# Pool's wait for the parameter loads, and a new order of the edge-numbering and parameter work in the Vector engine's pipelined step

A Trainium2 kernel in raw Bass, reviewed for correctness before it was run.

## The reference

~~~python
import numpy as np
import jax
import jax.numpy as jnp
def _softmax(x, axis=-1):
    return jax.nn.softmax(x, axis=axis)
def _gelu(x):
    return jax.nn.gelu(x, approximate=True)
def _silu(x):
    return jax.nn.silu(x)
def _sigmoid(x):
    return jax.nn.sigmoid(x)
def _layernorm(x, axis=-1, eps=1e-05):
    m = jnp.mean(x, axis=axis, keepdims=True)
    v = jnp.var(x, axis=axis, keepdims=True)
    return (x - m) / jnp.sqrt(v + eps)
def _scatter_add(tgt, idx, src, axis=0):
    return tgt.at[idx].add(src)
def _segment_sum(src, seg, n):
    return jax.ops.segment_sum(src, seg, n)
kernel_name = 'mk_adj_preln_d1_adj_r2_330335'
def setup_inputs(seed: int=0):
    np.random.seed(seed)
    _w = jnp.asarray
    def _rec_inputs():
        import jax
        import jax.numpy as jnp
        _gk = jax.random.key(seed)
        x = -0.003407 + 1.001 * jax.random.normal(jax.random.fold_in(_gk, 1), (64, 128, 128), jnp.float32)
        _a = jax.random.bernoulli(jax.random.fold_in(_gk, 2), 0.015625, (64, 128, 128))
        _a = jnp.logical_or(_a, jnp.swapaxes(_a, -1, -2))
        _a = jnp.logical_or(_a, jnp.eye(128, dtype=bool))
        _af = _a.astype(jnp.float32)
        _af = _af * jax.random.uniform(jax.random.fold_in(_gk, 3), (64, 128, 128), jnp.float32, 0.05, 1)
        adj = _af
        return (x, adj)
    x, adj = _rec_inputs()
    def _L0_gnn_setup():
        import jax, jax.numpy as jnp
        import numpy as np
        B, S, H, HID = (1, 512, 128, 128)
        LN_EPS = 1e-05
        def _layernorm(y, gamma, beta):
            mu = jnp.mean(y, axis=-1, keepdims=True)
            var = jnp.mean(jnp.square(y - mu), axis=-1, keepdims=True)
            return (y - mu) * jax.lax.rsqrt(var + LN_EPS) * gamma + beta
        key = jax.random.key(seed)
        ks = jax.random.split(key, 8)
        x = jax.random.normal(ks[0], (B, S, H), dtype=jnp.float32)
        adj = jax.random.uniform(ks[1], (B, S, S), dtype=jnp.float32)
        W1 = jax.random.normal(ks[2], (2 * H, HID), dtype=jnp.float32) / np.sqrt(2 * H)
        b1 = jnp.zeros((HID,), dtype=jnp.float32)
        W2 = jax.random.normal(ks[3], (HID, HID), dtype=jnp.float32) / np.sqrt(HID)
        b2 = jnp.zeros((HID,), dtype=jnp.float32)
        gamma = jnp.ones((HID,), dtype=jnp.float32)
        beta = jnp.zeros((HID,), dtype=jnp.float32)
        return {'x': x, 'adj': adj, 'W1': W1, 'b1': b1, 'W2': W2, 'b2': b2, 'gamma': gamma, 'beta': beta}
    _L0_gnn_all = _L0_gnn_setup()
    _L0_gnn_in = {k: v for k, v in _L0_gnn_all.items() if k in ('W1', 'b1', 'W2', 'b2', 'gamma', 'beta')}
    del _L0_gnn_all
    return {'x': x, 'adj': adj, 'L0_gnn_W1': _L0_gnn_in['W1'], 'L0_gnn_b1': _L0_gnn_in['b1'], 'L0_gnn_W2': _L0_gnn_in['W2'], 'L0_gnn_b2': _L0_gnn_in['b2'], 'L0_gnn_gamma': _L0_gnn_in['gamma'], 'L0_gnn_beta': _L0_gnn_in['beta']}
def reference(x, adj, L0_gnn_W1, L0_gnn_b1, L0_gnn_W2, L0_gnn_b2, L0_gnn_gamma, L0_gnn_beta):
    import jax
    import jax.numpy as jnp
    def _L0_gnn_ref(x, adj, W1, b1, W2, b2, gamma, beta):
        import jax, jax.numpy as jnp
        import numpy as np
        B, S, H, HID = (1, 512, 128, 128)
        LN_EPS = 1e-05
        def _layernorm(y, gamma, beta):
            mu = jnp.mean(y, axis=-1, keepdims=True)
            var = jnp.mean(jnp.square(y - mu), axis=-1, keepdims=True)
            return (y - mu) * jax.lax.rsqrt(var + LN_EPS) * gamma + beta
        hi = jnp.einsum('bsh,hk->bsk', x, W1[:H])
        hj = jnp.einsum('bsh,hk->bsk', x, W1[H:])
        h = jax.nn.relu(hi[:, :, None, :] + hj[:, None, :, :] + b1)
        y = jnp.einsum('bijk,kl->bijl', h, W2) + b2
        y = _layernorm(y, gamma, beta)
        out = jnp.einsum('bij,bijh->bih', adj, y)
        return out
    h = jnp.maximum(_layernorm(x, axis=-1), 0.0)
    x = x + _L0_gnn_ref(h, adj, L0_gnn_W1, L0_gnn_b1, L0_gnn_W2, L0_gnn_b2, L0_gnn_gamma, L0_gnn_beta)
    return x
_drawn_inputs = setup_inputs
def setup_inputs(seed=0):
    import zlib
    import numpy as np
    out = dict(_drawn_inputs(seed))
    spreads = {'L0_gnn_b1': (0.0, 0.1),
     'L0_gnn_b2': (0.0, 0.1),
     'L0_gnn_gamma': (1.0, 0.2),
     'L0_gnn_beta': (0.0, 0.1)}
    factors = {}
    for name, (base, spread) in spreads.items():
        noise = np.random.default_rng([zlib.crc32(name.encode()), seed]).standard_normal(out[name].shape)
        drawn = base * np.exp(spread * noise) if base else spread * noise
        out[name] = jnp.asarray(drawn.astype(out[name].dtype))
    for name, factor in factors.items():
        out[name] = (out[name] * factor).astype(out[name].dtype)
    return out
~~~

## The kernel before

This version failed with a data race:

~~~text
RaceCondition: Single-core race (core 0)
READ(beta_all) without proper synchronization with prior op WRITE(beta_all) that updates params_in to 112, but this READ only waited on params_in >= 0. The prior op is SDMA packets on HWDGE queue of SP (qSPDynamicHW) engines 0,1,2,3,4,5,6,7,8,9,10,11,12,13,14,15 (#8 on engine 0).
Prior Instruction I-60 :  SP DMACopy out=[dt.float32@beta_all_set:[[128, 128], [1, 128]]] in=[dt.float32@in_L0_gnn_beta_set:[[0, 128], [1, 128]]] queue=qSPDynamicHW mode=Copy oob_is_err=True cce_op=AluOpType.bypass single_packet=False ant_dge_precooked=True  update:S[params_in]+=16
Current Instruction I-280 :  PL TensorTensor wait:S[x_in0]>=16 out=[dt.float32@beta_x_set:[[128, 128], [1, 128]]] in=[dt.float32@beta_all_set:[[128, 128], [1, 128]], dt.float32@degree_g0_set:[[4, 128], [0, 128]]] op=AluOpType.mult  update:S[beta_done]++1
~~~

~~~python
import concourse.bass as bass
from concourse import mybir
from contextlib import ExitStack
def gnn_layer(nc, x, adj, w1, b1, w2, b2, gamma, beta, out):
    F32, F32R, F16, BF16, I32 = (mybir.dt.float32, mybir.dt.float32r, mybir.dt.float16,
                                 mybir.dt.bfloat16, mybir.dt.int32)
    ALU, ACT, AX = mybir.AluOpType, mybir.ActivationFunctionType, mybir.AxisListType
    BATCHES, NODES, FEAT = x.shape
    P = 128
    CHUNKS = 6
    EDGES = CHUNKS * P
    HALF = EDGES // 2
    WINDOWS = -(-NODES * NODES // EDGES)
    GB = 4
    GROUPS = BATCHES // GB
    BODY = 2 * GB
    HEAD = 2 * GB
    LOOPED = BATCHES - HEAD - BODY
    EPS = 1e-05
    assert NODES == P and FEAT == P and LOOPED % BODY == 0
    x_d = x.rearrange("b n f -> n b f")
    adj_d = adj.rearrange("b n m -> n b m")
    out_d = out.rearrange("b n f -> n b f")
    ctx = ExitStack()
    with ctx:
        def sb(name, shape, dt=F32):
            return ctx.enter_context(nc.sbuf_tensor(name, shape, dt))
        def pb(name, shape, dt=F32):
            return ctx.enter_context(nc.psum_tensor(name, shape, dt))
        def sem(name):
            return ctx.enter_context(nc.semaphore(name))
        ident = sb("ident", [P, P])
        before = sb("before", [P, P], BF16)
        upto = sb("upto", [P, P], BF16)
        minus_half = sb("minus_half", [P, CHUNKS])
        eps_x = sb("eps_x", [P, GB])
        eps_z = sb("eps_z", [P, CHUNKS])
        tri = sb("tri", [P, P])
        ones = sb("ones", [P, P], BF16)
        ones_f = sb("ones_f", [P, P])
        position = sb("position", [P, EDGES], F16)
        number = sb("number", [P, EDGES], F16)
        number_col = sb("number_col", [P, CHUNKS])
        restart = sb("restart", [P, GB * P], BF16)
        w1_sb = sb("w1_sb", [P, 2 * P])
        b1_col = sb("b1_col", [P, 1])
        w2_in = sb("w2_in", [P, P])
        w2_c = sb("w2_c", [P, P])
        b2_all = sb("b2_all", [P, P])
        b2_c = sb("b2_c", [P, P])
        b2_part = sb("b2_part", [P, 3, P], BF16)
        b2_rest = sb("b2_rest", [P, 2, P])
        b2_rows = sb("b2_rows", [P, 3, P], BF16)
        b2_k = sb("b2_k", [P, P], BF16)
        mean_w = sb("mean_w", [P, 2])
        gamma_all = sb("gamma_all", [P, P])
        gamma_s = sb("gamma_s", [P, P])
        beta_all = sb("beta_all", [P, P])
        window = sb("window", [P, 1])
        most = sb("most", [P, GB])
        most_1 = sb("most_1", [P, 1])
        most_i = sb("most_i", [P, 1], I32)
        x_g = [sb(f"x_g{i}", [P, GB, P]) for i in range(2)]
        adj_g = [sb(f"adj_g{i}", [P, GB, P]) for i in range(2)]
        res_g = [sb(f"res_g{i}", [P, GB, P]) for i in range(2)]
        out_g = [sb(f"out_g{i}", [P, GB, P]) for i in range(2)]
        edge_g = [sb(f"edge_g{i}", [P, GB * P], BF16) for i in range(2)]
        rank_g = [sb(f"rank_g{i}", [P, GB * P]) for i in range(2)]
        count_g = sb("count_g", [P, GB], BF16)
        bound_g = [sb(f"bound_g{i}", [P, 2 * GB]) for i in range(2)]
        stats_g = sb("stats_g", [P, GB, 6])
        mv_g = [sb(f"mv_g{i}", [P, GB, 2]) for i in range(2)]
        rstd_g = [sb(f"rstd_g{i}", [P, GB]) for i in range(2)]
        degree_g = [sb(f"degree_g{i}", [P, GB]) for i in range(2)]
        r = sb("r", [P, P])
        rT = sb("rT", [P, P])
        numbers = [sb(f"numbers{i}", [P, P], F32R) for i in range(2)]
        past = sb("past", [P, EDGES], F16)
        src_hot = [sb(f"src_hot{i}", [P, EDGES], F32R) for i in range(2)]
        dst_hot = sb("dst_hot", [P, EDGES], F32R)
        proj_hi = [sb(f"proj_hi{i}", [P, 2 * P], F32R) for i in range(2)]
        proj_lo = [sb(f"proj_lo{i}", [P, 2 * P], F32R) for i in range(2)]
        table = [sb(f"table{i}", [P, 4 * P], F32R) for i in range(2)]
        hidden = sb("hidden", [P, EDGES])
        z_sb = [sb(f"z_sb{i}", [P, EDGES]) for i in range(2)]
        square = sb("square", [P, EDGES])
        sumsq = sb("sumsq", [P, CHUNKS])
        rstd = sb("rstd", [P, CHUNKS])
        own = sb("own", [P, EDGES], BF16)
        weight = [sb(f"weight{i}", [P, EDGES]) for i in range(4)]
        scaled = [sb(f"scaled{i}", [P, P]) for i in range(2)]
        xvar = sb("xvar", [P, GB])
        var = sb("var", [P, CHUNKS])
        scratch = sb("scratch", [P, GB])
        beta_x = sb("beta_x", [P, P])
        bankA = pb("bankA", [P, 2, 512])
        bankZ = pb("bankZ", [P, 2, 512])
        bankW = pb("bankW", [P, CHUNKS, 2 * P])
        bankH = pb("bankH", [P, 512])
        edges_ps = bankA[:, :, 0:HALF]
        z_ps = bankZ[:, :, 0:HALF]
        out_ps = bankH[:, 0:P]
        bound_ps = bankH[:, 2 * P:2 * P + 2 * GB]
        xT_ps = bankH[:, 0:P]
        proj_ps = bankH[:, 0:2 * P]
        adjT_ps = bankH[:, 2 * P:3 * P]
        numT_ps = bankH[:, 3 * P:4 * P]
        def halves(t):
            return t.rearrange("p (a n) -> p a n", a=2)
        def chunk(t, k):
            return t[:, k * P:(k + 1) * P]
        def z_chunk(k):
            return bankZ[:, k // 3, (k % 3) * P:(k % 3 + 1) * P]
        r_done = sem("r_done")
        xT_done = sem("xT_done")
        rT_done = sem("rT_done")
        hi_done = sem("hi_done")
        lo_done = sem("lo_done")
        numbers_done = sem("numbers_done")
        past_done = sem("past_done")
        src_done = sem("src_done")
        tableT_done = sem("tableT_done")
        table_done = sem("table_done")
        adj_lo_done = sem("adj_lo_done")
        found_done = sem("found_done")
        dst_done = sem("dst_done")
        pre_done = sem("pre_done")
        hidden_done = sem("hidden_done")
        z_done = [sem(f"z_done{a}") for a in range(2)]
        sumsq_done = sem("sumsq_done")
        z_sb_done = [sem(f"z_sb_done{a}") for a in range(2)]
        var_done = sem("var_done")
        rstd_done = sem("rstd_done")
        rows_done = sem("rows_done")
        own_done = sem("own_done")
        weight_done = sem("weight_done")
        sum_done = sem("sum_done")
        scaled_done = sem("scaled_done")
        beta_done = sem("beta_done")
        base_done = sem("base_done")
        out_done = sem("out_done")
        edge_done = sem("edge_done")
        rank_done = sem("rank_done")
        count_done = sem("count_done")
        boundmm_done = sem("boundmm_done")
        bound_done = sem("bound_done")
        stats_done = sem("stats_done")
        mean_done = sem("mean_done")
        xvar_done = sem("xvar_done")
        xrstd_done = sem("xrstd_done")
        degree_done = sem("degree_done")
        x_in = [sem(f"x_in{i}") for i in range(2)]
        adj_in = [sem(f"adj_in{i}") for i in range(2)]
        res_in = [sem(f"res_in{i}") for i in range(2)]
        stored = [sem(f"stored{i}") for i in range(2)]
        params_in = sem("params_in")
        pool_set = sem("pool_set")
        const_set = sem("const_set")
        window_set = sem("window_set")
        flag_step = sem("flag_step")
        flag_set = sem("flag_set")
        block = ctx.enter_context(nc.Block())
        def reach(eng, s, value):
            if not isinstance(value, int) or value > 0:
                eng.wait_ge(s, value)
        def sweep(eng, step, done):
            for c in range(-3, HEAD):
                step(0, done, c, lambda b: 0 <= b < BATCHES)
            with eng.Fori(0, LOOPED - BODY + 1, BODY) as m:
                for c in range(HEAD, HEAD + BODY):
                    step(m, m + done, c, lambda b: True)
            for c in range(HEAD + LOOPED, BATCHES + GB):
                step(0, done, c, lambda b: 0 <= b < BATCHES)
        def sweeps(eng, make):
            sweep(eng, make(True), 0)
            if make.__name__ == "vector_steps":
                make.flag()
            eng.wait_ge(flag_set, 1)
            edges = eng.value_load(most_i[P - 1:P, 0:1], min_val=0, max_val=NODES * NODES)
            with eng.If(edges > EDGES):
                with eng.Fori(BATCHES, BATCHES * WINDOWS, BATCHES) as done:
                    if make.__name__ == "vector_steps":
                        make.advance(done)
                    sweep(eng, make(False), done)
        def groups_of(v, g):
            return (v // GB if isinstance(v, int) else v * 1 // GB) + g + 1
        def loads_of(v, g):
            return v * (16 // (2 * GB)) + 16 * (g // 2 + 1)
        @block.sync
        def _(sp):
            sp.dma_start(x_g[0][:, :, :], x_d[:, 0:GB, :]).then_inc(x_in[0], 16)
            sp.dma_start(adj_g[0][:, :, :], adj_d[:, 0:GB, :]).then_inc(adj_in[0], 16)
            for dst, src in ((w1_sb[:, 0:P], w1[0:P, :]), (w1_sb[:, P:2 * P], w1[P:2 * P, :]),
                             (b1_col[:, :], b1.rearrange("(k a) -> k a", a=1)), (w2_in[:, :], w2),
                             (b2_all[:, :], b2.partition_broadcast(P)),
                             (gamma_all[:, :], gamma.partition_broadcast(P)),
                             (beta_all[:, :], beta.partition_broadcast(P))):
                sp.dma_start(dst, src).then_inc(params_in, 16)
            def held(value):
                return value if isinstance(value, int) else sp.snap(value)
            def sync_steps(first):
                def step(m, v, c, live):
                    if c % GB == 3 and live(c - 4):
                        g = (c - 4) // GB
                        at = bass.ds(held(m + GB * g), GB)
                        sp.wait_ge(out_done, v + c - 4 + 1)
                        sp.dma_start(out_d[:, at, :], out_g[g % 2][:, :, :]).then_inc(stored[g % 2], 16)
                    g = c // GB + 1
                    if (c % GB == 0 or c == -3 and not first) and live(GB * g):
                        i = g % 2
                        at = bass.ds(held(m + GB * g), GB)
                        used = held(v + GB * (g - 1))
                        if not first:
                            used_out = held(v + GB * (g - 2) + GB)
                            last_store = held(loads_of(v, g) - 16 * GROUPS // 2)
                        if first:
                            reach(sp, base_done, used)
                        reach(sp, r_done, used)
                        reach(sp, tableT_done, used)
                        sp.dma_start(x_g[i][:, :, :], x_d[:, at, :]).then_inc(x_in[i], 16)
                        sp.dma_start(adj_g[i][:, :, :], adj_d[:, at, :]).then_inc(adj_in[i], 16)
                        if not first:
                            sp.wait_ge(stored[i], last_store)
                            sp.wait_ge(out_done, used_out)
                            sp.dma_start(res_g[i][:, :, :], out_d[:, at, :]).then_inc(res_in[i], 16)
                return step
            def all_stored(windows):
                for i in range(2):
                    sp.wait_ge(stored[i], 16 * (GROUPS // 2) * windows)
            sweep(sp, sync_steps(True), 0)
            all_stored(1)
            sp.wait_ge(flag_set, 1)
            edges = sp.value_load(most_i[P - 1:P, 0:1], min_val=0, max_val=NODES * NODES)
            with sp.If(edges > EDGES):
                with sp.Fori(BATCHES, BATCHES * WINDOWS, BATCHES) as done:
                    sweep(sp, sync_steps(False), done)
                all_stored(WINDOWS)
        @block.gpsimd
        def _(pool):
            pool.iota(position[:, :], [[1, EDGES]], base=0, channel_multiplier=0,
                      allow_small_or_imprecise_dtypes=True).then_inc(pool_set, 1)
            pool.iota(number_col[:, :], [[P, CHUNKS]], base=1, channel_multiplier=1,
                      allow_small_or_imprecise_dtypes=True).then_inc(pool_set, 1)
            pool.memset(ones_f[:, :], 1.0).then_inc(pool_set, 1)
            pool.memset(minus_half[:, :], -0.5).then_inc(pool_set, 1)
            pool.memset(eps_x[:, :], EPS).then_inc(pool_set, 1)
            pool.memset(eps_z[:, :], EPS * FEAT).then_inc(pool_set, 1)
            pool.wait_ge(pool_set, 6)
            for dst, op, base in ((ident, ALU.is_equal, 0), (tri, ALU.is_gt, 0)):
                pool.affine_select(out=dst[:, :], in_=ones_f[:, :], compare_op=op, fill=0.0, base=base,
                                   pattern=[[1, P]], channel_multiplier=-1).then_inc(pool_set, 1)
            def pool_steps(first):
                def step(m, v, c, live):
                    b = c
                    if live(b) and first:
                        g, k = b // GB, b % GB
                        pool.wait_ge(degree_done, (m // GB) + g + 1)
                        pool.wait_ge(x_in[g % 2], loads_of(v, g))
                        reach(pool, stored[g % 2], loads_of(v, g - 2))
                        reach(pool, base_done, v + b)
                        pool.tensor_tensor(beta_x[:, :], beta_all[:, :],
                                           degree_g[g % 2][:, k:k + 1].to_broadcast([P, P]),
                                           ALU.mult).then_inc(beta_done, 1)
                        pool.wait_ge(beta_done, v + b + 1)
                        pool.tensor_tensor(out_g[g % 2][:, k, :], x_g[g % 2][:, k, :], beta_x[:, :],
                                           ALU.add).then_inc(base_done, 1)
                    if live(c - 1):
                        b = c - 1
                        pool.wait_ge(sumsq_done, v + b + 1)
                        reach(pool, z_sb_done[1], v + b)
                        pool.tensor_tensor(var[:, :], sumsq[:, :], eps_z[:, :],
                                           ALU.add).then_inc(var_done, 1)
                        pool.wait_ge(var_done, v + b + 1)
                        pool.tensor_tensor(rstd[:, :], var[:, :], minus_half[:, :],
                                           ALU.pow).then_inc(rstd_done, 1)
                    b = c - 3
                    if live(b):
                        g, k = b // GB, b % GB
                        if first:
                            base = out_g[g % 2]
                            pool.wait_ge(base_done, v + b + 1)
                        else:
                            base = res_g[g % 2]
                            pool.wait_ge(res_in[g % 2], loads_of(v, g) - 16 * GROUPS // 2)
                            pool.wait_ge(stored[g % 2], loads_of(v, g - 2))
                        pool.wait_ge(scaled_done, v + b + 1)
                        pool.tensor_tensor(out_g[g % 2][:, k, :], base[:, k, :], scaled[b % 2][:, :],
                                           ALU.add).then_inc(out_done, 1)
                    if c % GB == 2 and live(c + 2):
                        g = (c + 2) // GB
                        pool.wait_ge(mean_done, groups_of(v, g))
                        reach(pool, xrstd_done, groups_of(v, g - 1))
                        pool.tensor_tensor(xvar[:, :], mv_g[g % 2][:, :, 1], eps_x[:, :],
                                           ALU.add).then_inc(xvar_done, 1)
                        pool.wait_ge(xvar_done, groups_of(v, g))
                        pool.tensor_tensor(rstd_g[g % 2][:, :], xvar[:, :], minus_half[:, 0:GB],
                                           ALU.pow).then_inc(xrstd_done, 1)
                return step
            sweeps(pool, pool_steps)
        @block.scalar
        def _(act):
            act.wait_ge(pool_set, 6)
            act.activation(scratch[:, :], eps_x[:, :], ACT.Copy)
            def scalar_steps(first):
                def step(m, v, c, live):
                    if live(c + 1):
                        b = c + 1
                        act.wait_ge(xT_done, v + b + 1)
                        act.activation(rT[:, :], xT_ps, ACT.Copy).then_inc(rT_done, 1)
                    if live(c - 1):
                        b = c - 1
                        reach(act, rstd_done, v + b)
                        for a in range(2):
                            act.wait_ge(z_done[a], v + b + 1)
                            for k in range(3 * a, 3 * a + 3):
                                last = act.activation(chunk(square, k), z_chunk(k), ACT.Square,
                                                      accum_out=sumsq[:, k:k + 1])
                        last.then_inc(sumsq_done, 1)
                    if live(c + 1):
                        b = c + 1
                        g, k = b // GB, b % GB
                        act.wait_ge(tableT_done, v + b + 1)
                        act.wait_ge(xrstd_done, groups_of(v, g))
                        act.activation(proj_hi[b % 2][:, :], proj_ps, ACT.Copy,
                                       scale=rstd_g[g % 2][:, k:k + 1]).then_inc(hi_done, 1)
                        act.activation(table[b % 2][:, 0:2 * P], bankH[:, 2 * P:4 * P], ACT.Copy)\
                           .then_inc(table_done, 1)
                    if live(c):
                        b = c
                        if first and c == 0:
                            act.wait_ge(params_in, 16 * 7)
                        act.wait_ge(pre_done, v + b + 1)
                        act.activation(halves(hidden[:, :]), edges_ps, ACT.Relu, bias=b1_col[:, 0:1])\
                           .then_inc(hidden_done, 1)
                    if live(c - 1):
                        b = c - 1
                        act.wait_ge(rstd_done, v + b + 1)
                        reach(act, sum_done, v + b - 1)
                        for a in range(2):
                            for k in range(3 * a, 3 * a + 3):
                                last = act.activation(chunk(z_sb[b % 2], k), z_chunk(k), ACT.Copy,
                                                      scale=rstd[:, k:k + 1])
                            last.then_inc(z_sb_done[a], 1)
                return step
            sweeps(act, scalar_steps)
        @block.vector
        def _(dve):
            made = [0]
            def then(ins):
                made[0] += 1
                ins.then_inc(window_set, 1)
                dve.wait_ge(window_set, made[0])
            then(dve.memset(restart[:, :], 1.0))
            dve.memset(ones[:, :], 1.0)
            dve.memset(window[:, :], 0.0)
            dve.memset(most[:, :], 0.0)
            for t in table:
                dve.memset(t[:, 3 * P:4 * P].bitcast(F32), 0.0)
            then(dve.memset(restart[:, :].rearrange("p (b n) -> p b n", b=GB)[:, :, 0:1], 0.0))
            dve.wait_ge(pool_set, 8)
            dve.tensor_scalar(number[:, :], position[:, :], 1.0, None, ALU.add)
            dve.tensor_copy(before[:, :], tri[:, :])
            dve.tensor_tensor(upto[:, :], tri[:, :], ident[:, :], ALU.add).then_inc(const_set, 1)
            def parameters():
                dve.wait_ge(params_in, 16 * 7)
                dve.tensor_reduce(mean_w[:, 0:1], w2_in[:, :], AX.X, ALU.add)
                then(dve.tensor_reduce(mean_w[:, 1:2], b2_all[:, :], AX.X, ALU.add))
                then(dve.tensor_scalar(mean_w[:, :], mean_w[:, :], 1.0 / FEAT, None, ALU.mult))
                dve.tensor_scalar(w2_c[:, :], w2_in[:, :], mean_w[:, 0:1], None, ALU.subtract)
                then(dve.tensor_scalar(b2_c[:, :], b2_all[:, :], mean_w[:, 1:2], None, ALU.subtract))
                then(dve.tensor_copy(b2_part[:, 0, :], b2_c[:, :]))
                then(dve.tensor_tensor(b2_rest[:, 0, :], b2_c[:, :], b2_part[:, 0, :], ALU.subtract))
                then(dve.tensor_copy(b2_part[:, 1, :], b2_rest[:, 0, :]))
                then(dve.tensor_tensor(b2_rest[:, 1, :], b2_rest[:, 0, :], b2_part[:, 1, :], ALU.subtract))
                then(dve.tensor_copy(b2_part[:, 2, :], b2_rest[:, 1, :]))
                for n in range(3):
                    last = dve.tensor_scalar(b2_rows[:, n, :], b2_part[:, n, :], ident[:, n:n + 1], None, ALU.mult)
                then(last)
                then(dve.tensor_tensor(b2_rows[:, 0, :], b2_rows[:, 0, :], b2_rows[:, 1, :], ALU.add))
                dve.tensor_tensor(b2_k[:, :], b2_rows[:, 0, :], b2_rows[:, 2, :], ALU.add)
                dve.tensor_scalar(gamma_s[:, :], gamma_all[:, :], float(FEAT) ** 0.5, None, ALU.mult)\
                   .then_inc(const_set, 1)
            def vector_steps(first):
                def step(m, v, c, live):
                    if first and c == 0:
                        parameters()
                    if live(c - 3):
                        b = c - 3
                        dve.wait_ge(sum_done, v + b + 1)
                        reach(dve, out_done, v + b - 1)
                        dve.tensor_tensor(scaled[b % 2][:, :], out_ps, gamma_s[:, :],
                                          ALU.mult).then_inc(scaled_done, 1)
                    if c % GB == 3 and live(c + 1):
                        g = (c + 1) // GB
                        i = g % 2
                        dve.wait_ge(boundmm_done, groups_of(v, g))
                        if first:
                            dve.tensor_tensor(most[:, :], bound_ps[:, GB:2 * GB], most[:, :], ALU.max)\
                               .then_inc(flag_step, 1)
                        dve.tensor_scalar(bound_g[i][:, :], bound_ps, window[:, 0:1], None, ALU.subtract)\
                           .then_inc(bound_done, 1)
                    if live(c):
                        b = c
                        dve.wait_ge(found_done, v + b + 1)
                        dve.tensor_tensor(halves(dst_hot[:, :]), edges_ps, halves(number[:, :]),
                                          ALU.is_equal).then_inc(dst_done, 1)
                    if live(c - 1):
                        b = c - 1
                        dve.wait_ge(own_done, v + b + 1)
                        reach(dve, sum_done, v + b - 3)
                        dve.tensor_tensor(weight[b % 4][:, :].rearrange("p (k n) -> p k n", k=CHUNKS),
                                          bankW[:, :, 0:P],
                                          own[:, :].rearrange("p (k n) -> p k n", k=CHUNKS),
                                          ALU.mult).then_inc(weight_done, 1)
                    if c % GB == 2 and live(c + 2):
                        g = (c + 2) // GB
                        i = g % 2
                        dve.wait_ge(x_in[i], loads_of(v, g))
                        for k in range(GB):
                            last = dve.bn_stats(stats_g[:, k, :], x_g[i][:, k, :])
                        last.then_inc(stats_done, 1)
                    if live(c + 1):
                        b = c + 1
                        g, k = b // GB, b % GB
                        at = slice(k * P, (k + 1) * P)
                        first_edge = bound_g[g % 2][:, k:k + 1]
                        end_edge = bound_g[g % 2][:, GB + k:GB + k + 1]
                        dve.wait_ge(bound_done, groups_of(v, g))
                        dve.scalar_tensor_tensor(numbers[b % 2][:, :], rank_g[g % 2][:, at], first_edge,
                                                 edge_g[g % 2][:, at], ALU.add, ALU.mult)\
                           .then_inc(numbers_done, 1)
                        dve.tensor_scalar(past[:, :], position[:, :], end_edge, None, ALU.is_ge)\
                           .then_inc(past_done, 1)
                        dve.wait_ge(past_done, v + b + 1)
                        dve.scalar_tensor_tensor(src_hot[b % 2][:, :], position[:, :], first_edge,
                                                 past[:, :], ALU.is_ge, ALU.subtract)\
                           .then_inc(src_done, 1)
                    if c % GB == 1 and live(c + 3):
                        g = (c + 3) // GB
                        i = g % 2
                        dve.wait_ge(adj_in[i], loads_of(v, g))
                        dve.tensor_scalar(edge_g[i][:, :], adj_g[i][:, :, :].rearrange("p b n -> p (b n)"),
                                          0.0, None, ALU.not_equal).then_inc(edge_done, 1)
                        dve.wait_ge(edge_done, groups_of(v, g))
                        dve.tensor_tensor_scan(rank_g[i][:, :], restart[:, :], edge_g[i][:, :], 0.0,
                                               ALU.mult, ALU.add).then_inc(rank_done, 1)
                    if c % GB == 2 and live(c + 2):
                        g = (c + 2) // GB
                        i = g % 2
                        dve.wait_ge(stats_done, groups_of(v, g))
                        dve.wait_ge(rank_done, groups_of(v, g))
                        dve.tensor_copy(count_g[:, :], rank_g[i][:, P - 1:GB * P:P]).then_inc(count_done, 1)
                        for k in range(GB):
                            last = dve.bn_aggr(mv_g[i][:, k, :], stats_g[:, k, :])
                        last.then_inc(mean_done, 1)
                    if c % GB == 3 and live(c + 1) and first:
                        g = (c + 1) // GB
                        dve.tensor_reduce(degree_g[g % 2][:, :], adj_g[g % 2][:, :, :], AX.X, ALU.add)\
                           .then_inc(degree_done, 1)
                    if live(c + 1):
                        b = c + 1
                        g, k = b // GB, b % GB
                        dve.wait_ge(table_done, v + b + 1)
                        dve.scalar_tensor_tensor(proj_lo[b % 2][:, :], proj_ps, rstd_g[g % 2][:, k:k + 1],
                                                 proj_hi[b % 2][:, :].bitcast(F32), ALU.mult, ALU.subtract)\
                           .then_inc(lo_done, 1)
                        dve.tensor_tensor(table[b % 2][:, 2 * P:3 * P], adjT_ps,
                                          table[b % 2][:, 0:P].bitcast(F32), ALU.subtract)\
                           .then_inc(adj_lo_done, 1)
                    if live(c + 2):
                        b = c + 2
                        g, k = b // GB, b % GB
                        dve.wait_ge(mean_done, groups_of(v, g))
                        reach(dve, xT_done, v + b)
                        dve.tensor_scalar(r[:, :], x_g[g % 2][:, k, :], mv_g[g % 2][:, k, 0:1], 0.0,
                                          ALU.subtract, ALU.max).then_inc(r_done, 1)
                    if live(c):
                        b = c
                        dve.wait_ge(rows_done, v + b + 1)
                        dve.tensor_tensor(own[:, :].rearrange("p (k n) -> p k n", k=CHUNKS),
                                          bankW[:, :, P:2 * P],
                                          number_col[:, :].unsqueeze(2).to_broadcast([P, CHUNKS, P]),
                                          ALU.is_equal).then_inc(own_done, 1)
                return step
            def flag():
                dve.wait_ge(flag_step, GROUPS)
                dve.tensor_reduce(most_1[:, :], most[:, :], AX.X, ALU.max).then_inc(flag_step, 1)
                dve.wait_ge(flag_step, GROUPS + 1)
                dve.tensor_copy(most_i[:, :], most_1[:, :]).then_inc(flag_set, 1)
            sweep(dve, vector_steps(True), 0)
            flag()
            dve.wait_ge(flag_set, 1)
            edges = dve.value_load(most_i[P - 1:P, 0:1], min_val=0, max_val=NODES * NODES)
            with dve.If(edges > EDGES):
                with dve.Fori(BATCHES, BATCHES * WINDOWS, BATCHES) as done:
                    dve.wait_ge(bound_done, groups_of(done, -1))
                    dve.tensor_scalar(window[:, :], window[:, :], float(EDGES), None, ALU.add)
                    sweep(dve, vector_steps(False), done)
        @block.tensor
        def _(pe):
            pe.wait_ge(const_set, 1)
            def tensor_steps(first):
                def step(m, v, c, live):
                    if live(c):
                        b = c
                        pe.wait_ge(src_done, v + b + 1)
                        pe.wait_ge(numbers_done, v + b + 1)
                        reach(pe, hidden_done, v + b)
                        for a in range(2):
                            last = pe.matmul(bankA[:, a, 0:HALF], numbers[b % 2][:, :],
                                             src_hot[b % 2][:, a * HALF:(a + 1) * HALF], start=True, stop=True)
                        last.then_inc(found_done, 1)
                    for a in range(2):
                        if live(c - 1):
                            b = c - 1
                            if first and b == 0:
                                pe.wait_ge(const_set, 2)
                            pe.wait_ge(hidden_done, v + b + 1)
                            reach(pe, z_sb_done[a], v + b)
                            pe.matmul(bankZ[:, a, 0:HALF].rearrange("p (k n) -> p k n", n=P), ones[:, :],
                                      b2_k[:, :].unsqueeze(1).to_broadcast([P, HALF // P, P]),
                                      start=True, stop=False, skip_group_check=True)
                            for k in range(3 * a, 3 * a + 3):
                                last = pe.matmul(z_chunk(k), chunk(hidden, k), w2_c[:, :],
                                                 start=False, stop=True, skip_group_check=True)
                            last.then_inc(z_done[a], 1)
                        if live(c + 1) and a == 0:
                            b = c + 1
                            pe.wait_ge(r_done, v + b + 1)
                            reach(pe, adj_lo_done, v + b)
                            reach(pe, scaled_done, v + b - 3)
                            if b % GB == 0:
                                pe.wait_ge(bound_done, groups_of(v, b // GB))
                            pe.transpose(xT_ps, r[:, :], ident[:, :]).then_inc(xT_done, 1)
                    if live(c + 1):
                        b = c + 1
                        g, k = b // GB, b % GB
                        if first and b == 0:
                            pe.wait_ge(params_in, 16 * 7)
                        pe.wait_ge(rT_done, v + b + 1)
                        pe.matmul(proj_ps, rT[:, :], w1_sb[:, :], start=True, stop=True)
                        pe.wait_ge(numbers_done, v + b + 1)
                        pe.wait_ge(adj_in[g % 2], loads_of(v, g))
                        pe.transpose(adjT_ps, adj_g[g % 2][:, k, :], ident[:, :])
                        pe.transpose(numT_ps, numbers[b % 2][:, :].bitcast(F32), ident[:, :])\
                          .then_inc(tableT_done, 1)
                    if live(c):
                        b = c
                        pe.wait_ge(dst_done, v + b + 1)
                        pe.wait_ge(lo_done, v + b + 1)
                        for n, (t, at, hot) in enumerate(
                                ((proj_hi, 0, src_hot[b % 2]), (proj_lo, 0, src_hot[b % 2]),
                                 (proj_hi, P, dst_hot), (proj_lo, P, dst_hot))):
                            for a in range(2):
                                last = pe.matmul(bankA[:, a, 0:HALF], t[b % 2][:, at:at + P],
                                                 hot[:, a * HALF:(a + 1) * HALF], start=(n == 0), stop=(n == 3))
                        last.then_inc(pre_done, 1)
                    if live(c):
                        b = c
                        pe.wait_ge(adj_lo_done, v + b + 1)
                        reach(pe, weight_done, v + b)
                        for k in range(CHUNKS):
                            for n in range(2):
                                last = pe.matmul(bankW[:, k, :], chunk(dst_hot, k),
                                                 table[b % 2][:, 2 * n * P:2 * (n + 1) * P],
                                                 start=(n == 0), stop=(n == 1))
                        last.then_inc(rows_done, 1)
                    if c % GB == 2 and live(c + 2):
                        g = (c + 2) // GB
                        pe.wait_ge(count_done, groups_of(v, g))
                        reach(pe, adj_lo_done, v + max(c + 2, 0))
                        reach(pe, scaled_done, v + max(c - 2, 0))
                        pe.matmul(bound_ps[:, 0:GB], before[:, :], count_g[:, :], start=True, stop=True)
                        pe.matmul(bound_ps[:, GB:2 * GB], upto[:, :], count_g[:, :], start=True, stop=True)\
                          .then_inc(boundmm_done, 1)
                    if live(c - 2):
                        b = c - 2
                        reach(pe, adj_lo_done, v + min(b + 4, BATCHES))
                        reach(pe, scaled_done, v + b)
                        pe.wait_ge(weight_done, v + b + 1)
                        pe.wait_ge(z_sb_done[1], v + b + 1)
                        for k in range(CHUNKS):
                            last = pe.matmul(out_ps, chunk(weight[b % 4], k), chunk(z_sb[b % 2], k),
                                             start=(k == 0), stop=(k == CHUNKS - 1))
                        last.then_inc(sum_done, 1)
                return step
            sweeps(pe, tensor_steps)
_INS = ['x', 'adj', 'L0_gnn_W1', 'L0_gnn_b1', 'L0_gnn_W2', 'L0_gnn_b2', 'L0_gnn_gamma', 'L0_gnn_beta']
def kernel(**inputs):
    import numpy as _np
    import concourse.bacc as _bacc
    from concourse import mybir as _mybir
    from concourse.bass_utils import run_bass_kernel_spmd as _run
    nc = _bacc.Bacc("TRN2", target_bir_lowering=False, num_devices=1)
    arrays, args = {}, []
    for name in _INS:
        a = _np.ascontiguousarray(inputs[name])
        arrays[f"in_{name}"] = a
        args.append(nc.dram_tensor(f"in_{name}", a.shape, _mybir.dt.from_np(a.dtype), kind="ExternalInput").ap())
    out = nc.dram_tensor("out", inputs["x"].shape, _mybir.dt.float32, kind="ExternalOutput").ap()
    gnn_layer(nc, *args, out)
    r = _run(nc, [arrays], core_ids=[0])
    return r.results[0]["out"]
~~~

## The change

The change makes the Pool engine wait for all seven parameter loads before it first multiplies `beta_all` by the degrees, which closes the reported race. It also moves the two Vector instructions that produce `numbers` and `past` for the next batch into a helper, `number_edges`. The helper runs at the top of a step, or right after new bounds are formed, so that TensorE gets its transposes' input sooner. The one-time `parameters()` work moves behind the first batches' critical instructions, just before `own`.

~~~diff
--- before.py
+++ after.py
@@ -253,8 +253,10 @@
                 def step(m, v, c, live):
                     b = c
                     if live(b) and first:
                         g, k = b // GB, b % GB
+                        if b == 0:
+                            pool.wait_ge(params_in, 16 * 7)
                         pool.wait_ge(degree_done, (m // GB) + g + 1)
                         pool.wait_ge(x_in[g % 2], loads_of(v, g))
                         reach(pool, stored[g % 2], loads_of(v, g - 2))
                         reach(pool, base_done, v + b)
@@ -379,12 +381,23 @@
                 then(dve.tensor_tensor(b2_rows[:, 0, :], b2_rows[:, 0, :], b2_rows[:, 1, :], ALU.add))
                 dve.tensor_tensor(b2_k[:, :], b2_rows[:, 0, :], b2_rows[:, 2, :], ALU.add)
                 dve.tensor_scalar(gamma_s[:, :], gamma_all[:, :], float(FEAT) ** 0.5, None, ALU.mult)\
                    .then_inc(const_set, 1)
+            def number_edges(v, b):
+                g, k = b // GB, b % GB
+                at = slice(k * P, (k + 1) * P)
+                first_edge = bound_g[g % 2][:, k:k + 1]
+                end_edge = bound_g[g % 2][:, GB + k:GB + k + 1]
+                dve.wait_ge(bound_done, groups_of(v, g))
+                dve.scalar_tensor_tensor(numbers[b % 2][:, :], rank_g[g % 2][:, at], first_edge,
+                                         edge_g[g % 2][:, at], ALU.add, ALU.mult)\
+                   .then_inc(numbers_done, 1)
+                dve.tensor_scalar(past[:, :], position[:, :], end_edge, None, ALU.is_ge)\
+                   .then_inc(past_done, 1)
             def vector_steps(first):
                 def step(m, v, c, live):
-                    if first and c == 0:
-                        parameters()
+                    if c % GB != 3 and live(c + 1):
+                        number_edges(v, c + 1)
                     if live(c - 3):
                         b = c - 3
                         dve.wait_ge(sum_done, v + b + 1)
                         reach(dve, out_done, v + b - 1)
@@ -398,8 +411,9 @@
                             dve.tensor_tensor(most[:, :], bound_ps[:, GB:2 * GB], most[:, :], ALU.max)\
                                .then_inc(flag_step, 1)
                         dve.tensor_scalar(bound_g[i][:, :], bound_ps, window[:, 0:1], None, ALU.subtract)\
                            .then_inc(bound_done, 1)
+                        number_edges(v, c + 1)
                     if live(c):
                         b = c
                         dve.wait_ge(found_done, v + b + 1)
                         dve.tensor_tensor(halves(dst_hot[:, :]), edges_ps, halves(number[:, :]),
@@ -421,17 +435,9 @@
                         last.then_inc(stats_done, 1)
                     if live(c + 1):
                         b = c + 1
                         g, k = b // GB, b % GB
-                        at = slice(k * P, (k + 1) * P)
                         first_edge = bound_g[g % 2][:, k:k + 1]
-                        end_edge = bound_g[g % 2][:, GB + k:GB + k + 1]
-                        dve.wait_ge(bound_done, groups_of(v, g))
-                        dve.scalar_tensor_tensor(numbers[b % 2][:, :], rank_g[g % 2][:, at], first_edge,
-                                                 edge_g[g % 2][:, at], ALU.add, ALU.mult)\
-                           .then_inc(numbers_done, 1)
-                        dve.tensor_scalar(past[:, :], position[:, :], end_edge, None, ALU.is_ge)\
-                           .then_inc(past_done, 1)
                         dve.wait_ge(past_done, v + b + 1)
                         dve.scalar_tensor_tensor(src_hot[b % 2][:, :], position[:, :], first_edge,
                                                  past[:, :], ALU.is_ge, ALU.subtract)\
                            .then_inc(src_done, 1)
@@ -473,8 +479,10 @@
                         dve.wait_ge(mean_done, groups_of(v, g))
                         reach(dve, xT_done, v + b)
                         dve.tensor_scalar(r[:, :], x_g[g % 2][:, k, :], mv_g[g % 2][:, k, 0:1], 0.0,
                                           ALU.subtract, ALU.max).then_inc(r_done, 1)
+                    if first and c == 0:
+                        parameters()
                     if live(c):
                         b = c
                         dve.wait_ge(rows_done, v + b + 1)
                         dve.tensor_tensor(own[:, :].rearrange("p (k n) -> p k n", k=CHUNKS),
~~~

## The check

The check is the build for the chip, then a run in the instruction-level simulator with its race detector on. The run must end, and the outputs must be finite and agree with the reference within bounds. The ways it can end:

A. it passes
B. a data race: two accesses to the same memory (SBUF, PSUM or DRAM) that nothing orders, a PSUM bank conflict among them
C. a semaphore race: a wait that different increments can meet, or an increment or clear that is not ordered with a wait and can change what the wait sees
D. deadlock or hang: instructions wait on each other for ever, whether the build finds the cycle, the simulator stops, or the run times out
E. NaN or inf turns up in an output or on the way
F. wrong values: finite, but they differ from the reference by more than the check allows
G. a read of memory that was never written or still holds another tile's data, or an access out of bounds
H. the build refuses the kernel: no space, an operand or instruction that the hardware rules do not allow, or a check of the builder such as low-precision accumulation
I. the chip stops the program with an error

## The review, before the run

**The reported race.** SP issues seven loads on `params_in`, 7·16 = 112. Pool now runs `pool.wait_ge(params_in, 16 * 7)` at b = 0, before the first read of `beta_all`. Closed.

**Moved `parameters()`.** It depends only on DMA and earlier constants. TensorE needs `w2_c` and `b2_k` at c = 1, behind `pe.wait_ge(const_set, 2)`. `rows(0)`, which `own(0)` awaits, does not need that count. `gamma_s` is first read at c = 3, after `weight(0)` has waited for `own_done`, which follows it in the queue. Safe.

**Deadlock.** In step c, `number_edges(c+1)` waits only for `bound_done` of a group whose bounds were formed earlier. At c % 4 == 3 it comes right after that group's bounds. The chain numbers(c+1) → transposes → `table_done` → `proj_lo` → `out` has no back edge. Pool's `base(c)` needs the degrees from Vector step 4g−1 and the store of group g−2, whose last `out` is Pool step 4g−2. No cycle.

**`numbers[b % 2]`.** The write for c+1 replaces c−1. Its readers are found(c−1), awaited through `found_done` in step c−1, and the transpose of c−1, covered by `table_done` in step c−2. Safe.

**`src_hot`, `dst_hot`, `own`.** `src_hot` stays after the wait for found(c), which TensorE issues after pre(c−1). `own(c)` waits for rows(c), and that waits for `weight_done`. Safe.

**PSUM.** bankA, bankZ, bankW and bankH use 2+2+3+1 = 8 banks. Sharing of bankH is ordered by `adj_lo_done`, `scaled_done` and `bound_done`. The Trainium skill's PSUM page asks for guarding by bank, and these waits do so.

**Pool buffers.** `beta_x` is rewritten only after `reach(pool, base_done, v + b)`. `out_g` waits for `stored`. The reload of `x_g` waits for `base_done`. Safe.

**Numerics and counts.** The three-part b2, the `FEAT ** 0.5` folded into gamma, and beta times degree all match the reference. Edges number about 632 per graph with a deviation near 31, so the 768 limit should hold and the overflow branch should not run.

**`past`: least trust.** It is one buffer. `src_hot` for batch c reads it in step c−1, and the next `past` is written for batch c+1 in step c. Previously that write stood after `dve.wait_ge(found_done, v + b + 1)`. Since found(c) waits for `src_done`, that wait proved the read finished. Now the write precedes it, both at the top of the step and in the c % 4 == 3 branch.

The first case is src_hot(0) at c = −1 against past(1) at c = 0. Between them Vector waits for `table_done` ≥ 1, `mean_done` ≥ 1, `xT_done` ≥ 1 and `bound_done` ≥ 1. `table_done` comes from ACT after `tableT_done`, and TensorE got there on `const_set`, `count_done`, `bound_done`, `numbers_done`, `r_done`, `rT_done`, `params_in` and `adj_in`. None passes through `src_done`. The wait for `past_done` covers only the write of `past`, not its reader.

Both instructions are on the Vector engine, so in-order issue probably protects the data on the chip. The Trainium skill's VectorE page shows that program order alone does not make a same-engine read-after-write safe, but it does not cover a write after a read. The question is whether the detector exempts that case. The kernel treats it as needing a wait elsewhere: the analogous `beta_x` on Pool carries an explicit `base_done` wait, and `xvar` carries `xrstd_done`. A `src_done` wait or a second `past` buffer would settle it.

Chances: A 40, B 50, C 2, D 3, E 1, F 2, G 1, H 1, I 0.

Forecast: B

## The result

The version failed with a data race.

~~~text
RaceCondition: Single-core race (core 0)
WRITE(past) without proper synchronization with prior op READ(past) which is DVE instruction #27, but this WRITE is only synchronized with DVE instructions through #26.
Prior Instruction I-2462 : DVE TensorScalarPtr wait:S[past_done]>=1 out=[dt.float32r@src_hot0_set:[[768, 128], [1, 768]]] in=[dt.float16@position_set:[[768, 128], [1, 768]], dt.float32@bound_g0_set:[[8, 128], [1, 1]], dt.float16@past_set:[[768, 128], [1, 768]]] op0=AluOpType.is_ge reverse0=False op1=AluOpType.subtract reverse1=False apply_transpose=False is_tensor_scalar_addr=False is_scalar_tensor_tensor=True is_tensor_tensor_scan=False negate_second_output=False  update:S[src_done]++1
Current Instruction I-2472 : DVE TensorScalarPtr out=[dt.float16@past_set:[[768, 128], [1, 768]]] in=[dt.float16@position_set:[[768, 128], [1, 768]], dt.float32@bound_g0_set+5:[[8, 128], [1, 1]]] op0=AluOpType.is_ge reverse0=False op1=AluOpType.bypass reverse1=False apply_transpose=False is_tensor_scalar_addr=False is_scalar_tensor_tensor=False is_tensor_tensor_scan=False negate_second_output=False  update:S[past_done]++1
~~~

## The repair

A later version passed the same check. Against the failing version:

~~~diff
--- before.py
+++ after.py
@@ -391,6 +391,7 @@
                 dve.scalar_tensor_tensor(numbers[b % 2][:, :], rank_g[g % 2][:, at], first_edge,
                                          edge_g[g % 2][:, at], ALU.add, ALU.mult)\
                    .then_inc(numbers_done, 1)
+                reach(dve, src_done, v + b)
                 dve.tensor_scalar(past[:, :], position[:, :], end_edge, None, ALU.is_ge)\
                    .then_inc(past_done, 1)
             def vector_steps(first):
~~~

## Why

**The fault.** `past` is a single buffer: `past = sb("past", [P, EDGES], F16)`. `src_hot` for batch b reads it in step b−1, and batch b+1 overwrites it in step b.

Before the change, that overwrite came later in step b than this Vector wait, issued before `dst_hot`:

`dve.wait_ge(found_done, v + b + 1)`

TensorE raises `found_done` for batch b only after its own `pe.wait_ge(src_done, v + b + 1)`. The wait therefore proved, through TensorE, that the read of `past` had finished. That wait does not name `past`, yet it ordered the reuse.

The change moved the write into `number_edges`. That helper runs at the top of the step, or right after the new bounds. Both places precede the `found_done` wait, so that proof is gone.

**How the message arises.** The prior instruction waits for `past_done` >= 1, so it is `src_hot` of batch 0, issued in step c = −1. The current one reads `bound_g0_set+5`. Column GB + k = 5 means k = 1, so it is `past` of batch 1, issued in step c = 0.

The Vector instructions can be counted, one per call:

- Setup gives #1 to #10: six memsets, `restart` again, `number`, `before`, `upto`.
- Step −3 gives `edge_g` and the scan, #11 and #12.
- Step −2 gives four `bn_stats`, `count_g`, four `bn_aggr` and `r`, #13 to #22.
- Step −1 gives `most`, `bound_g`, `numbers` and `past`, #23 to #26, then `src_hot` as #27.

Five more follow: `degree_g`, `proj_lo`, the adjacency remainder in `table`, `r` and `numbers` of batch 1. Then comes the reported write.

The waits up to that write prove little. `table_done` leads back through TensorE to `numbers_done`, which is #25. `xT_done` leads back to `r_done`, which is #22. `bound_done` proves #24. The wait for `past_done` proves #26, the write of `past` and not its reader. This is the tool's "only synchronized with DVE instructions through #26".

By reading, later steps with c % GB == 0, or with c % GB == 1 after c = 1, have the same gap: the write at the top of step c precedes the waits that lead back to `src_hot` of batch c. In the c % GB == 3 branch from c = 3 on, the wait for `boundmm_done` leads back to `adj_lo_done` of batch c, which Vector raises after that read, so by the tool's way of counting ("through #26") the write there is probably still ordered. The run reported only the first pair.

**The repair.** The one added line is

`reach(dve, src_done, v + b)`

`src_done` rises once per batch, in `src_hot`. For b = 1 and v = 0 the wait is `src_done` >= 1, which is #27. In general it proves that `src_hot` of batch b−1 has read `past` before batch b overwrites it. At b = 0 of the first sweep the value is 0 and `reach` emits nothing.

The line cannot deadlock, because the awaited instruction stands earlier in the same Vector queue. It states the missing order, so it is a cure as well as an answer to the checker.

**What is unrelated.** `pool.wait_ge(params_in, 16 * 7)` answers the earlier `beta_all` race and stays in the passing version. The early write of `numbers` also stays unchanged there, ahead of the added wait, so it is not at fault.

**Not settled.** Nothing shown measures what the added wait costs. A second `past` buffer was not run.

## On a chip

Probably only the checker objects: both instructions are in the Vector engine's strict FIFO queue, with five other Vector instructions between them in the reported case. The Trainium skill's VectorE page measures stale same-engine reads after writes, and says that one intervening Vector instruction removes them, but it gives no measurement of a write after a read. Harmlessness is therefore an inference; no chip run is shown.

## The review in hindsight

The review was right, and the deciding step was to ask what had ordered the old write. It found that the write "stood after `dve.wait_ge(found_done, v + b + 1)`" and that found(c) in turn waits for `src_done`.

It then took the first pair, src_hot(0) against past(1), listed the waits between them and concluded "None passes through `src_done`". It also saw that the wait for `past_done` "covers only the write of `past`, not its reader". The tool reported exactly that pair, and the `src_done` wait it proposed is the repair.

It left open "whether the detector exempts that case" and gave A 40. No material before this run showed how the detector treats a write after a read on one engine. Its evidence for B was the kernel's own waits on `beta_x` and `xvar`. Both are on Pool, so they suggested the rule for Vector without proving it. That is a fair limit rather than a flaw.

## What to carry to other kernels

When an instruction moves earlier in an engine's stream, list every wait it used to stand behind and ask which buffers each one protected, including those reached only through another engine's chain. For a single buffer that is rewritten each trip, check the wait on the last reader's semaphore; the writer's own semaphore says nothing about that reader. In this run the race detector did not accept program order on the Vector engine for a write after a read, so check that same-engine reuse stands behind a wait, direct or through another engine's chain, that proves the read has finished.
